# A change to a kernel

A Trainium2 kernel in raw Bass. Each change is traced through the code before it is run; then its result is given, and at the end why.

## The inputs

From the reference program:

~~~python
kernel_name = 'mk_gps_d1_gnn_r8_de25e9'
~~~

The reference program's inputs, by name, type and shape:

~~~text
x: float32 [2500, 256]
src: int32 [80000]
dst: int32 [80000]
L0_gnn_W_l: float32 [256, 256]
L0_gnn_W_r: float32 [256, 256]
L0_gnn_att: float32 [4, 64]
L0_gnn_bias: float32 [256]
L0_gnn_gamma: float32 [256]
L0_gnn_beta: float32 [256]
L0_mix_W_qk: float32 [2, 256, 256]
L0_mix_b_qk: float32 [2, 256]
L0_mix_W_v: float32 [256, 256]
L0_mix_b_v: float32 [256]
L0_mix_gamma: float32 [256]
L0_mix_beta: float32 [256]
L0_ffn_gate_w: float32 [256, 8]
L0_ffn_gate_b: float32 [8]
L0_ffn_w1: float32 [8, 256, 1024]
L0_ffn_b1: float32 [8, 1024]
L0_ffn_w2: float32 [8, 1024, 256]
L0_ffn_b2: float32 [8, 256]
~~~

## The kernel

This version passes the check below. Parts that the changes do not touch are left out, as marked.

~~~python
from contextlib import ExitStack
import concourse.bass as bass
from concourse import mybir
F32 = mybir.dt.float32
BF16 = mybir.dt.bfloat16
I32 = mybir.dt.int32
I16 = mybir.dt.int16
U32 = mybir.dt.uint32
ALU = mybir.AluOpType
ACT = mybir.ActivationFunctionType
AX = mybir.AxisListType
P = 128
NODES, DIM = 2500, 256
HEADS, HEAD = 4, 64
EDGES = 80000
TILES = -(-NODES // P)
PAD = TILES * P
LAST = NODES - (TILES - 1) * P
GROUPS = EDGES // P
SPAN = 32
PASSES = -(-NODES // SPAN)
SUBS = GROUPS + PASSES
G = 4
QUADS = SUBS // G
RUN = 8
SUBS_RUN = RUN * G
RUNS = QUADS // RUN
RING = 2 * RUN
TURNS = QUADS // RING
CHUNKS = -(-SUBS // P)
SUBS_PAD = CHUNKS * P
QUAD_EDGES = G * P
ROW = DIM + HEADS
ROW3 = 3 * DIM
HCOLS = HEAD + 1
ACC = HEADS * HCOLS
PEN = P + 1
ROWS = PEN + 2 * P
LAST_BASE = (PAD - P) // SPAN
assert GROUPS * P == EDGES and QUADS * G == SUBS and RUNS * RUN == QUADS and TURNS * RING == QUADS
BIG = 1e30
# ... lines 42 to 45 left out
CTS = [CT, CT, CT, CAP - 3 * CT]
TRASH = EXPERTS * CAP
# ... lines 48 to 53 stand in the diff
    eng.sem_inc(m.met, 1)
class Chain:
    def __init__(self, eng, sem, base):
        self.eng, self.sem, self.base, self.n = eng, sem, base, 0
    def step(self, ins, settled=None):
        self.n += 1
        ins.then_inc(self.sem, 1)
        self.eng.wait_ge(self.sem, self.base + self.n)
        if settled:
            settle(self.eng, settled)
# ... lines 64 to 67 left out
def sem_set(nc, ctx, prefix, names):
    sems = {}
    for name in names.split():
        if name[-1] == "*":
            sems[name[:-1]] = [semaphore(nc, ctx, f"{prefix}_{name[:-1]}{i}") for i in range(2)]
        else:
            sems[name] = semaphore(nc, ctx, f"{prefix}_{name}")
    return sems
def semaphore(nc, ctx, name):
    if isinstance(ctx, list):
        ctx.append(nc.alloc_semaphore(name=name))
        return ctx[-1]
    return ctx.enter_context(nc.semaphore(name))
# ... lines 81 to 84 left out
def memory(nc, ctx):
    m = Memory()
    def sb(name, shape, dt=F32):
        return ctx.enter_context(nc.sbuf_tensor(name, shape, dt))
    def dram(name, shape, dt=F32):
        return nc.dram_tensor(name, shape, dt, kind="Internal").ap()
    m.ident = sb("ident", [P, P])
    m.ones = sb("ones", [P, P])
# ... lines 93 to 96 left out
    m.xn = sb("xn_rows", [P, TILES, DIM + 1])
    m.xnt = sb("xnt_rows", [P, TILES, DIM])
    m.att_relu = sb("att_relu", [P, DIM])
    m.w_mix = sb("w_mix", [P, 2, DIM])
    m.b_mix = sb("b_mix", [1, DIM])
# ... lines 102 to 109 left out
    m.bank = [ctx.enter_context(nc.psum_tensor(f"bank{i}", [P, 512], F32)) for i in range(8)]
# ... lines 111 to 115 left out
    m.constants = ctx.enter_context(nc.semaphore("constants"))
    m.prepared = ctx.enter_context(nc.semaphore("prepared"))
    m.weights_in = [ctx.enter_context(nc.semaphore(f"weights_in{q}")) for q in range(2)]
    m.met = ctx.enter_context(nc.semaphore("met"))
    m.d_xl = dram("d_xl", (PAD, ROW))
    m.d_xr = dram("d_xr", (PAD, ROW3), BF16)
    m.d_rel = dram("d_rel", (SUBS_PAD, P), BF16)
    m.d_rows = dram("d_rows", (SUBS_PAD, ROWS))
# ... lines 124 to 140 stand in the diff
    m.w1 = sb("w1_rows", [P, 2, 2, FF])
    m.w2 = sb("w2_rows", [P, 2, FCH, DIM])
    m.b1 = sb("b1_cols", [P, 2, FCH])
    m.b2 = sb("b2_cols", [P, 2, 2])
def rstd_pool(pool, out, var, halves):
    return pool.tensor_tensor(out, var, halves, ALU.pow)
def survey(nc, ctx, m, a):
    sb = lambda name, shape, dt=F32: ctx.enter_context(nc.sbuf_tensor(name, shape, dt))
    s = sem_set(nc, m.front, "sur", "ends att blank ones ident tri ids iotas later zeros half var rstd xn aug chain "
                "wa scaled norm fixed endsps passed walkps places shifts gathered links shiftps turned turnps taken linksps tables stored "
                "xtps xt right left hi keys rest mid xr xl peak")
    FOURS = TILES // 4
# ... lines 153 to 169 left out
    turn_i = sb("n_turn_i", [PASSES, G, TILES], I32)
    diag_i = sb("n_diag_i", [P, P], I32)
    at_i = sb("n_at_i", [P, CHUNKS], I32)
    end_i = sb("n_end_i", [P, G], I32)
# ... lines 174 to 184 stand in the diff
    walk = sb("n_walk", [P, 3, CHUNKS])
    place = sb("n_place", [P, CHUNKS])
# ... lines 187 to 200 stand in the diff
    down = sb("n_down", [P, P])
    down_last = sb("n_down_last", [P, P])
# ... lines 203 to 216 left out
    st = sb("a_st", [P, 2, 4, 6])
    mv = sb("a_mv", [P, TILES, 2])
    ve = sb("a_ve", [P, TILES])
    rs = sb("a_rs", [P, TILES])
    neghalf = sb("a_neghalf", [P, 4])
    rest = sb("a_rest", [P, 2, DIM])
    xl = sb("a_xl", [P, 4, ROW])
# ... lines 224 to 230 left out
    ps_shift = m.bank[6][:, 64:64 + 2 * CHUNKS].rearrange("p (k c) -> p k c", k=2)
# ... lines 232 to 235 left out
    half = 512
    def by_sub(column):
        return column.unsqueeze(2).to_broadcast([P, CHUNKS, P])
    with nc.Block() as block:
        @block.sync
        def _(sp):
# ... lines 242 to 278 left out
            for n in range(TILES):
# ... lines 280 to 289 left out
                if n == 18:
                    sp.wait_ge(s["tables"], 2)
                    sp.dma_start(m.d_rows.rearrange("(c p) e -> p c e", p=P), rows[:, :, :]).then_inc(s["stored"], 16)
            sp.wait_ge(s["tables"], 3)
            sp.dma_start(m.links[0:1, :, :].rearrange("o k (c p) -> o (k c) p", p=P), links_t[:, :]).then_inc(s["stored"], 16)
            for r in range(4):
# ... lines 296 to 301 stand in the diff
                cols = slice(4 * b, 4 * b + 4)
                pool.wait_ge(s["var"], b + 1)
                rstd_pool(pool, rs[:, cols], ve[:, cols], neghalf[:, :]).then_inc(s["rstd"], 1)
# ... lines 305 to 308 left out
            pool.memset(m.ones[:, :], 1.0).then_inc(s["ones"], 1)
            pool.memset(m.ident[:, :], 0.0).then_inc(s["ones"], 1)
# ... lines 311 to 344 left out
        def _(dve):
# ... lines 346 to 355 left out
                dve.tensor_scalar(ve[:, 4 * b:4 * b + 4], mv[:, 4 * b:4 * b + 4, 1], LN_EPS, None, ALU.add).then_inc(s["var"], 1)
# ... lines 357 to 380 left out
                dve.tensor_copy(number[:, :], number_i[:, :]).then_inc(s["chain"], 1)
                dve.tensor_scalar(limit[:, :], number_i[:, :], float(SPAN), None, ALU.mult).then_inc(s["chain"], 1)
                dve.tensor_scalar(hit[:, :, :], turn_i[:, :, :], 0.0, None, ALU.is_equal).then_inc(s["chain"], 1)
                dve.tensor_copy(m.lane[:, :], ids[:, 0:1, 0]).then_inc(s["chain"], 1)
                dve.wait_ge(s["ends"], 16)
                dve.tensor_copy(ends[:, :], ends_i[:, :]).then_inc(s["chain"], 1)
                dve.wait_ge(s["chain"], 4)
                dve.tensor_reduce(turn[:, :], hit[:, :, :], AX.X, ALU.add).then_inc(s["chain"], 1)
                dve.tensor_scalar(quadrant[:, :], m.lane[:, :], float(SPAN), None, ALU.is_ge).then_inc(s["chain"], 1)
                dve.wait_ge(s["chain"], 7)
                dve.tensor_copy(lanes[:, :, :], turn[:, :].unsqueeze(2).to_broadcast([PASSES, G, SPAN])).then_inc(s["chain"], 1)
# ... lines 392 to 415 left out
                dve.tensor_scalar(passed[:, :], sub_i[:, :], first_at[:, 0:1], None, ALU.is_ge).then_inc(s["passed"], 1)
                dve.tensor_scalar(passed_quad[:, :], quad_i[:, :], first_at[:, 0:1], None, ALU.is_ge).then_inc(s["passed"], 1)
# ... lines 418 to 441 left out
                dve.tensor_scalar(start[:, 0, :], walk[:, 0, :], float(SPAN), None, ALU.mult).then_inc(s["chain"], 1)
                dve.tensor_scalar(start[:, 1, :], walk[:, 1, :], float(LAST_BASE), float(SPAN), ALU.min, ALU.mult).then_inc(s["chain"], 1)
                dve.tensor_scalar(start[:, 2, :], walk[:, 2, :], float(-P), 1.0, ALU.mult, ALU.add).then_inc(s["chain"], 1)
# ... lines 445 to 465 left out
                dve.tensor_copy(src[:, :, :], src_i[:, :, :]).then_inc(s["turned"], 1)
            def span_offsets():
                dve.tensor_tensor(rel[:, :, :], dst[:, :, :], by_sub(start[:, 0, :]), ALU.subtract).then_inc(s["chain"], 1)
                dve.tensor_tensor(cyc[:, :, :], dst[:, :, :], by_sub(start[:, 2, :]), ALU.add).then_inc(s["chain"], 1)
# ... lines 470 to 478 left out
                dve.tensor_tensor(cyc[:, :, :], cyc[:, :, :], inside[:, :, :], ALU.mult).then_inc(s["turned"], 1)
                dve.tensor_tensor(rel[:, :, :], dst[:, :, :], by_sub(start[:, 1, :]), ALU.subtract).then_inc(s["chain"], 1)
# ... lines 481 to 485 left out
                dve.tensor_tensor(rows[:, :, 1:P], dst[:, :, 1:P], dst[:, :, 0:P - 1], ALU.not_equal).then_inc(s["chain"], 1)
# ... lines 487 to 489 left out
                dve.tensor_tensor(single[:, :], dst[:, :, 0], dst[:, :, P - 1], ALU.is_equal).then_inc(s["chain"], 1)
                dve.tensor_tensor(same[:, 0, :], ps_shift[:, 0, :], dst[:, :, 0], ALU.is_equal).then_inc(s["chain"], 1)
                dve.tensor_tensor(same[:, 1, :], ps_shift[:, 1, :], walk[:, 0, :], ALU.is_equal).then_inc(s["chain"], 1)
# ... lines 493 to 495 left out
                dve.tensor_scalar(rows[:, :, 1:P], rows[:, :, 1:P], -BIG, None, ALU.mult).then_inc(s["chain"], 1)
# ... lines 497 to 511 left out
                dve.tensor_tensor(links[:, 0, :], single[:, :], join[:, 0:CHUNKS], ALU.mult).then_inc(s["chain"], 1)
                dve.tensor_copy(links[:, 1, :], join[:, 0:CHUNKS]).then_inc(s["chain"], 1)
                ch.n += 2
                ch.step(dve.tensor_scalar(goes_on[:, :], ps_next, inner1[:, 0:1], None, ALU.mult))
                dve.tensor_tensor(links[:, 2, :], single[:, :], goes_on[:, :], ALU.mult).then_inc(s["chain"], 1)
                dve.tensor_copy(links[:, 3, :], goes_on[:, :]).then_inc(s["chain"], 1)
# ... lines 518 to 658 left out
        def _(act):
# ... lines 660 to 671 left out
            def left_part(n):
# ... lines 673 to 675 left out
                act.copy(xl[:, n % 4, :], ps_l[:, 0:ROW]).then_inc(s["xl"], 1)
                act.wait_ge(s["xl"], n + 1)
                settle(act, m)
                act.dma_start(m.d_xl[n * P:n * P + P, :], xl[:, n % 4, :]).then_inc(stored_l[n % 4], 16)
            rows_turned(0)
            for n in range(TILES):
                if n + 1 < TILES:
                    rows_turned(n + 1)
# ... lines 684 to 813 stand in the diff
STORE_LAG = CLOSE_LAG + 4
SHARED = QUADS - WEIGH_LAG
class Quad:
# ... lines 817 to 819 left out
        self.at = self.slot % RUN
# ... lines 821 to 825 left out
    def known(self):
        return isinstance(self.k, int)
# ... lines 828 to 831 left out
def over_quads(eng, body, behind=0):
    for slot in range(RING):
        body(Quad(0, slot))
    with eng.Fori(1, TURNS - 1) as turn:
        for slot in range(RING):
            body(Quad(turn, slot))
    for slot in range(RING + behind):
        body(Quad(TURNS - 1, slot))
# ... lines 840 to 850 stand in the diff
    edge = sb("e_edge", [P, 2, G, DIM])
    score = sb("e_score", [P, 2, HEADS, SUBS_RUN])
    rows = sb("e_rows", [P, 2, ROWS])
    fwd_link = sb("e_fwd_link", [1, HEADS, SUBS_RUN + 1], BF16)
    bwd_link = sb("e_bwd_link", [1, HEADS, SUBS_RUN], BF16)
    run = sb("e_run", [P, P])
    top = sb("e_top", [P, P])
# ... lines 858 to 860 left out
    fwd = sb("e_fwd", [1, 2, HEADS, SUBS_RUN + 1])
    bwd = sb("e_bwd", [1, P + 1])
    carried = sb("e_carried", [1, 2, HEADS, SUBS_RUN])
    cols = sb("e_cols", [P, 2])
# ... lines 865 to 868 left out
    prod = sb("e_prod", [P, 2, G, HEADS, HCOLS])
# ... lines 870 to 875 stand in the diff
    ps_ends = m.bank[6][0:1, P:3 * P]
# ... lines 877 to 886 left out
    with nc.Block() as block:
        @block.sync
        def _(sp):
# ... lines 890 to 898 left out
            def load_rows(q):
# ... lines 900 to 904 left out
                sp.dma_start(rows[:, p, :], m.d_rows[subs, :].unsqueeze(0).to_broadcast([HEADS, SUBS_RUN, ROWS])).then_inc(s["rows"][p], 16)
            def store(q):
                r = q.slot % 4
                sp.wait_ge(s["acc"], q.k + 1)
                settle(sp, m)
                sp.dma_start(m.d_hist[bass.ds(q.k * P, P), :], flat(acc[:, r, :, :])).then_inc(stored[r], 16)
            def quad(q):
                if q.exists():
                    load(q)
                    if q.at == 0:
# ... lines 915 to 934 stand in the diff
                for g in range(G):
                    at = q.at * G + g
                    column = m.idx[:, q.k * G + g:q.k * G + g + 1] if q.known() else idx[p][:, at:at + 1]
                    pool.indirect_dma_start(xl[:, q.slot * G + g, :], None, m.d_xl, bass.IndirectOffsetOnAxis(
                        ap=column, axis=0)).then_inc(gathered[q.slot], 16)
            over_quads(pool, quad)
        @block.vector
# ... lines 942 to 949 stand in the diff
                if q.since(2):
# ... lines 951 to 1011 left out
                dve.tensor_tensor_scan(top[:, back], rows[:, p, 1:PEN][:, back], run[:, back], -BIG, ALU.add, ALU.max).then_inc(s["top"], 1)
# ... lines 1013 to 1040 left out
                dve.tensor_copy(cols[:, :], ps_cols).then_inc(s["cols"], 1)
# ... lines 1042 to 1062 left out
            def quad(q):
# ... lines 1064 to 1066 left out
                at = q.at if closing else None
# ... lines 1068 to 1101 left out
                if at == 1:
                    first_gap(o)
                    first_drop(o)
                if at == 2:
# ... lines 1106 to 1116 stand in the diff
                pe.wait_ge(s["sel"], q.k + 1)
                if q.since(2):
# ... lines 1119 to 1130 left out
            def turn_scores(o):
                p = o.slot // RUN
                pe.wait_ge(s["lin"], o.run + 1)
# ... lines 1134 to 1139 stand in the diff
                if o.since(RUN):
                    pe.wait_ge(s["old"], o.run)
                pe.transpose(ps_ends[:, 0:P], top[:, P - 1:P], m.ident[:, :])
                pe.transpose(ps_ends[:, P:2 * P], top[:, 0:1], m.ident[:, :]).then_inc(s["ends"], 1)
            def carry_cols(o):
# ... lines 1145 to 1148 left out
                last.then_inc(s["cols"], 1)
            def turn_tops(o):
                pe.wait_ge(s["tops"], o.run + 1)
                pe.transpose(ps_turn, tops[:, :], m.ident[:, :]).then_inc(s["topped"], 1)
            def spread_factor(o):
# ... lines 1154 to 1156 left out
                settle(pe, m)
                pe.matmul(ps_fac, selt[0:1, o.slot % 2, 0, :], f[:, :], start=True, stop=True).then_inc(s["fac"], 1)
            def sums(q):
                b = q.slot % 2
# ... lines 1161 to 1166 stand in the diff
                for g in range(G):
                    last = pe.matmul(ps_agg[b], selt[:, b, g, :], flat(prod[:, b, g, :, :]), start=(g == 0), stop=(g == G - 1))
                last.then_inc(s["agg"], 1)
            def quad(q):
                o = q.ago(RUN + q.at)
                at = q.at if o.exists() and q.since(RUN) else None
# ... lines 1173 to 1180 left out
                if q.since(CLOSE_LAG):
                    sums(q.ago(CLOSE_LAG))
                if at == 1:
# ... lines 1184 to 1189 stand in the diff
            def decay(o):
                act.wait_ge(s["drop"], 2 * o.run + 2)
                if o.since(RUN):
                    act.wait_ge(s["f"], o.run)
                act.activation(rr[:, :], drop[:, :], ACT.Exp).then_inc(s["rr"], 1)
# ... lines 1195 to 1210 left out
            def links(o):
                if o.since(RUN):
                    act.wait_ge(s["bwd"], o.run)
                    settle(act, m)
                act.copy(fwd_link[:, :, 1:SUBS_RUN + 1], spread_link(0, o)).then_inc(s["links"], 1)
                act.copy(bwd_link[:, :, :], spread_link(2, o)).then_inc(s["links"], 1)
            def quad(q):
                o = q.ago(RUN + q.at)
                closing = q.since(RUN) and o.exists()
                if q.at == 0 and closing:
                    links(o)
                if q.at == 1 and (not q.known() or q.k == RUN + 1):
# ... lines 1223 to 1230 stand in the diff
    sb = lambda name, shape, dt=F32: ctx.enter_context(nc.sbuf_tensor(name, shape, dt))
    s = sem_set(nc, m.sems, "upd", "init row den share out neg_part low_e mixps hid stats1 aggr1 var1 rstd1 turned x1 stats2 aggr2 var2 rstd2 shift norm normps normt logits gex gexed oh posps gate_chain packed placed kept scattered")
    fetched = [m.sems.enter_context(nc.semaphore(f"upd_fetched{b}")) for b in range(TILES // 4)]
    bias, gamma, beta, gate_w, gate_b = m.bias, m.gamma, m.beta, m.gate_w, m.gate_b
    FOURS = TILES // 4
    acc = sb("u_acc", [P, TILES, HEADS, HCOLS])
# ... lines 1237 to 1240 left out
    st = sb("u_st", [P, 4, 6])
# ... lines 1242 to 1247 left out
    shift = sb("u_shift", [P, TILES])
    neghalf = sb("u_neghalf", [P, 4])
# ... lines 1250 to 1254 left out
    mx = sb("u_mx", [P, TILES])
# ... lines 1256 to 1267 left out
    at = sb("u_at", [P, TILES])
# ... lines 1269 to 1279 left out
    def mix(n):
        return ps_mix[n // 4 % 2][n % 4 // 2][:, n % 2 * DIM:n % 2 * DIM + DIM]
    with nc.Block() as block:
        @block.sync
        def _(sp):
            for e in range(2):
                load_expert(sp, m, a, e, e)
            for b in range(FOURS):
                sp.wait_ge(s["x1"], 4 * b + 4)
                if b < FOURS - 1:
                    sp.dma_start(a.out[4 * b * P:(4 * b + 4) * P, :].rearrange("(t p) c -> p t c", p=P), x1[:, 4 * b:4 * b + 4, :]).then_inc(s["kept"], 16)
            full = TILES - 1
            sp.dma_start(a.out[4 * (FOURS - 1) * P:full * P, :].rearrange("(t p) c -> p t c", p=P), x1[:, 4 * (FOURS - 1):full, :]).then_inc(s["kept"], 16)
            sp.dma_start(a.out[full * P:NODES, :], x1[0:LAST, full, :]).then_inc(s["kept"], 16)
            sp.wait_ge(s["kept"], 16 * (FOURS + 1))
        @block.gpsimd
        def _(pool):
            pool.memset(neghalf[:, :], -0.5).then_inc(s["init"], 1)
            pool.memset(go_on[:, :, :], 1.0).then_inc(s["init"], 1)
            pool.memset(pack[:, :, DIM + 2:HEAD_COLS], 0.0).then_inc(s["packed"], 1)
            pool.wait_ge(s["init"], 2)
            pool.memset(go_on[:, :, 0:1], 0.0).then_inc(s["init"], 1)
            for n in range(TILES):
                pool.indirect_dma_start(acc[:, n, :, :].rearrange("p h c -> p (h c)"), None, m.d_hist,
                                        bass.IndirectOffsetOnAxis(ap=m.final[:, n:n + 1], axis=0)).then_inc(fetched[n // 4], 16)
            def roots(b, var, ve, rs, done):
                cols = slice(4 * b, 4 * b + 4)
                pool.wait_ge(s[var], b + 1)
                rstd_pool(pool, rs[:, cols], ve[:, cols], neghalf[:, :]).then_inc(s[done], 1)
            for b in range(FOURS + 1):
                if b < FOURS:
                    roots(b, "var1", ve1, rs1, "rstd1")
                if b >= 1:
                    roots(b - 1, "var2", ve2, rs2, "rstd2")
            pool.wait_ge(s["packed"], 3)
            pool.wait_ge(s["placed"], 1)
            pool.wait_ge(s["norm"], TILES)
            for n in range(TILES):
                pool.indirect_dma_start(m.d_in, bass.IndirectOffsetOnAxis(ap=place_all[:, n:n + 1], axis=0),
                                        pack[:, n, :], None).then_inc(s["scattered"], 16)
            pool.wait_ge(s["scattered"], 16 * TILES)
        @block.scalar
        def _(act):
            def lows(b):
                q = b % 2
                act.wait_ge(s["out"], b + 1)
                if b >= 2:
                    act.wait_ge(s["hid"], 2 * b - 3)
                act.activation(low[:, q, :, :], out[:, q, :, :], ACT.Relu, scale=-1.0).then_inc(s["neg_part"], 1)
                act.wait_ge(s["neg_part"], b + 1)
                act.activation(low[:, q, :, :], low[:, q, :, :], ACT.Exp, scale=-1.0).then_inc(s["low_e"], 1)
            def normals(b):
                act.wait_ge(s["shift"], b + 1)
                for n in range(4 * b, 4 * b + 4):
                    act.activation(norms[:, n, :], x1[:, n, :], ACT.Identity, bias=shift[:, n:n + 1], scale=rs2[:, n:n + 1]).then_inc(s["norm"], 1)
                for n in range(4 * b, 4 * b + 4):
                    act.wait_ge(s["normps"], n + 1)
                    if n >= 2:
                        act.wait_ge(s["logits"], n - 1)
                    act.copy(normt[:, n % 2, :], ps_t[n % 2][:, 0:DIM]).then_inc(s["normt"], 1)
            for b in range(FOURS + 3):
                if b < FOURS:
                    lows(b)
                if b >= 3:
                    normals(b - 3)
            act.wait_ge(s["gex"], 1)
            act.activation(flat(ex), flat(lg), ACT.Exp).then_inc(s["gexed"], 1)
# ... lines 1347 to 1489 left out
def experts(nc, ctx, m, a):
    sb = lambda name, shape, dt=F32: ctx.enter_context(nc.sbuf_tensor(name, shape, dt))
# ... lines 1492 to 1494 left out
    rows = [spare[r // 2][:, r % 2, :, :] for r in range(4)]
# ... lines 1496 to 1507 left out
    with nc.Block() as block:
        @block.sync
        def _(sp):
            def load_rows(e):
                if e >= 4:
                    sp.wait_ge(s["out"], (e - 3) * 2)
                for j in range(4):
                    lo = e * CAP + j * CT
                    sp.dma_start(rows[e % 4][0:CT, j, :], m.d_in[lo:lo + CT, :]).then_inc(landed[e % 4], 16)
            for e in range(4):
                load_rows(e)
            for e in range(2, EXPERTS):
                sp.wait_ge(s["y"], (e - 1) * 2)
                load_expert(sp, m, a, e, e % 2)
                if e + 2 < EXPERTS:
                    load_rows(e + 2)
            for q in range(2):
                sp.wait_ge(s["stored"][q], 64 * (EXPERTS // 2))
        @block.gpsimd
        def _(pool):
            pool.memset(yt[:, :, CAP:4 * CT], 0.0).then_inc(s["blank"], 1)
            for i, value in enumerate((0.0, 1e4, -1e4)):
                pool.memset(subst[:, i, :, :], value).then_inc(s["blank"], 1)
            for e in range(EXPERTS):
                q = e % 2
                pool.wait_ge(s["index"], 2 * e + 2)
                for j, n in enumerate(CTS):
                    if j % 2 == 0:
                        pool.wait_ge(s["out"], 2 * e + j // 2 + 1)
                    pool.indirect_dma_start(a.out, bass.IndirectOffsetOnAxis(ap=index[0:n, q, j:j + 1], axis=0), out[0:n, q, j, :], None,
                                            bounds_check=NODES - 1, oob_is_err=False).then_inc(s["stored"][q], 16)
# ... lines 1539 to 1590 left out
        def _(act):
            def keep_rows(e):
                for half in range(2):
                    act.wait_ge(s["rowst"], e * 2 + 1 + half)
                    act.copy(rowst[:, e % 2, half, :], m.bank[half][:, 0:CAP]).then_inc(s["rowsb"], 1)
            keep_rows(0)
            for e in range(EXPERTS):
                q = e % 2
                act.wait_ge(m.weights_in[q], (e // 2 + 1) * WL)
                for f in range(FCH):
                    act.wait_ge(s["up"], e * FCH + f + 1)
                    act.activation(hid[:, f, :], m.bank[2 + f % 2][:, 0:CAP], ACT.Relu, bias=b1[:, q, f:f + 1]).then_inc(s["hid"], 1)
                if e + 1 < EXPERTS:
                    keep_rows(e + 1)
                for to in range(2):
                    act.wait_ge(s["down"], e * 2 + to + 1)
                    if e >= 1:
                        act.wait_ge(s["yt"], e * 4)
                    act.activation(yt[:, to, 0:CAP], m.bank[4 + to][:, 0:CAP], ACT.Identity, bias=b2[:, q, to:to + 1]).then_inc(s["y"], 1)
        @block.vector
        def _(dve):
# ... lines 1612 to 1654 left out
def graph_block(nc, x, src, dst, W_l, W_r, att, bias, gamma, beta, W_qk, b_qk, W_v, b_v, mix_gamma, mix_beta,
                gate_w, gate_b, w1, b1, w2, b2, out):
    a = Arrays()
    a.x, a.src, a.dst, a.out = x, src, dst, out
    a.W_l, a.W_r, a.att, a.bias, a.gamma, a.beta = W_l, W_r, att, bias, gamma, beta
    a.W_qk, a.b_qk, a.W_v, a.b_v, a.mix_gamma, a.mix_beta = W_qk, b_qk, W_v, b_v, mix_gamma, mix_beta
    a.gate_w, a.gate_b, a.w1, a.b1, a.w2, a.b2 = gate_w, gate_b, w1, b1, w2, b2
    with ExitStack() as whole:
# ... lines 1663 to 1677 stand in the diff
                with ExitStack() as buffers:
                    stage(nc, buffers, m, a)
def kernel(**inputs):
# ... lines 1681 to 1686 left out
    for name in _INS:
        a = _np.ascontiguousarray(inputs[name])
        arrays[f"in_{name}_dram"] = a
        args.append(nc.dram_tensor(f"in_{name}_dram", a.shape, _mybir.dt.from_np(a.dtype), kind="ExternalInput").ap())
    args.append(nc.dram_tensor("out_0_dram", (NODES, DIM), F32, kind="ExternalOutput").ap())
# ... lines 1692 to 1694 left out
~~~

## The check

Each version is built for the chip and then run in the instruction-level simulator with its race detector on. The run must end, and the outputs must be finite and agree with the reference within bounds. A version can fail by a data race, a semaphore race, a deadlock, NaN or inf, wrong values, a read of memory that it has not written, or a refusal by the build. The simulator fills memory that was never written with NaN and refuses most reads of bytes that still belong to an earlier tile.

## Change 1, to the kernel above

~~~diff
--- before.py
+++ after.py
@@ -48,6 +48,7 @@
 HEAD_COLS = DIM + 4
 PACK = HEAD_COLS + DIM
 ZERO_ROWS = 4
+KEYS_AT = RING * G // 2
 LN_EPS = 1e-5
 CONSTANTS = 20 * 16
 def settle(eng, m):
@@ -124,17 +125,37 @@
     m.d_hist = dram("d_hist", (QUADS * P, ACC))
     m.d_in = dram("d_in", (TRASH + PAD, PACK))
     return m
-def front_memory(nc, ctx, m):
+def shared_memory(nc, ctx, m):
     def sb(name, shape, dt=F32):
         return ctx.enter_context(nc.sbuf_tensor(name, shape, dt))
-    m.w_q = sb("w_q", [P, 2, DIM])
-    m.w_v = sb("w_v", [P, 2, DIM])
-    m.bv = sb("b_v", [P, DIM])
-    m.bk_row = sb("b_k_row", [1, DIM])
+    m.ring = sb("gathered_rows", [P, RING * G, ROW])
     m.cols = sb("lambda_cols", [P, 2, 4])
-    m.keys = sb("key_rows", [P, TILES, DIM])
-    m.key_max = sb("key_max", [P, DIM])
-    m.zero = sb("zero", [P, ZERO_ROWS, PACK])
+    early = m.ring[:, 0:KEYS_AT, :].rearrange("p n c -> p (n c)")
+    late = m.ring[:, KEYS_AT + TILES:RING * G, :].rearrange("p n c -> p (n c)")
+    m.early, m.used = early, 0
+    m.keys = m.ring[:, KEYS_AT:KEYS_AT + TILES, 0:DIM]
+    at = 0
+    def take(n):
+        nonlocal at
+        at += n
+        return late[:, at - n:at]
+    m.w_q = take(2 * DIM).rearrange("p (h c) -> p h c", h=2)
+    m.w_v = take(2 * DIM).rearrange("p (h c) -> p h c", h=2)
+    m.ctxt = take(2 * (DIM + 1)).rearrange("p (h c) -> p h c", h=2)
+    m.ctx_turned = take(2 * DIM).rearrange("p (h c) -> p h c", h=2)
+    m.bv = take(DIM)
+    m.bk_row = take(DIM)[0:1, :]
+    m.key_max = take(DIM)
+def early_view(m, partitions, *shape):
+    n = 1
+    for size in shape:
+        n *= size
+    m.used += n
+    assert m.used <= KEYS_AT * ROW
+    view = m.early[0:partitions, m.used - n:m.used]
+    return view if len(shape) == 1 else view.rearrange("p (a b) -> p a b", a=shape[0])
+def front_memory(nc, ctx, m):
+    m.zero = ctx.enter_context(nc.sbuf_tensor("zero", [P, ZERO_ROWS, PACK], F32))
 def back_memory(nc, ctx, m):
     def sb(name, shape, dt=F32):
         return ctx.enter_context(nc.sbuf_tensor(name, shape, dt))
@@ -174,11 +195,11 @@
     tile_i = sb("n_tile_i", [P, TILES], I32)
     number = sb("n_number", [PASSES, 1])
     limit = sb("n_limit", [PASSES, 1])
-    junk = sb("n_junk", [PASSES, GROUPS])
+    junk = early_view(m, PASSES, GROUPS)
     below = sb("n_below", [PASSES, 2])
     first_at = sb("n_first_at", [PASSES, 1])
-    passed = sb("n_passed", [PASSES, SUBS_PAD])
-    passed_quad = sb("n_passed_quad", [PASSES, SUBS_PAD])
+    passed = early_view(m, PASSES, SUBS_PAD)
+    passed_quad = early_view(m, PASSES, SUBS_PAD)
     hit = sb("n_hit", [PASSES, G, TILES])
     turn = sb("n_turn", [PASSES, G])
     lanes = sb("n_lanes", [PASSES, G, SPAN])
@@ -187,14 +208,14 @@
     row_of = sb("n_row_of", [P, CHUNKS], I32)
     dst_i = sb("n_dst_i", [P, CHUNKS, P], I32)
     src_i = sb("n_src_i", [P, CHUNKS, P], I32)
-    dst = sb("n_dst", [P, CHUNKS, P])
-    src = sb("n_src", [P, CHUNKS, P])
+    dst = early_view(m, P, CHUNKS, P)
+    src = early_view(m, P, CHUNKS, P)
     start = sb("n_start", [P, 3, CHUNKS])
-    rel = sb("n_rel", [P, CHUNKS, P])
-    inside = sb("n_inside", [P, CHUNKS, P])
-    cyc = sb("n_cyc", [P, CHUNKS, P])
+    rel = early_view(m, P, CHUNKS, P)
+    inside = early_view(m, P, CHUNKS, P)
+    cyc = early_view(m, P, CHUNKS, P)
     rel16 = sb("n_rel16", [P, CHUNKS, P], BF16)
-    rows = sb("n_rows", [P, CHUNKS, ROWS])
+    rows = early_view(m, P, CHUNKS, ROWS)
     held = sb("n_held", [P, 2, CHUNKS + 1])
     up = sb("n_up", [P, P])
     up_first = sb("n_up_first", [P, P])
@@ -296,6 +317,7 @@
                 sp.wait_ge(stored_r[r], 16 * FOURS)
                 sp.wait_ge(stored_l[r], 16 * FOURS)
             sp.wait_ge(s["stored"], 48)
+            sp.wait_ge(m.prepared, m.zero_stored)
         @block.gpsimd
         def _(pool):
             def roots(b):
@@ -684,130 +706,6 @@
                 right_part(n)
                 middle_part(n)
                 left_part(n)
-def lambdas(nc, ctx, m, a):
-    sb = lambda name, shape, dt=F32: ctx.enter_context(nc.sbuf_tensor(name, shape, dt))
-    s = sem_set(nc, m.front, "lam", "maxps top topps shift shiftps less e ctxps ctx turnedps turned chain lam var rstd wqps wq bn mixps mix")
-    FOURS = TILES // 4
-    mx = sb("l_mx", [P, 2])
-    shift = sb("l_shift", [1, DIM])
-    ctxt = sb("l_ctxt", [P, 2, DIM + 1])
-    acc = sb("l_acc", [P, 2, DIM])
-    rz = sb("l_rz", [P, 2])
-    lam = sb("l_lam", [P, 2, DIM])
-    bn = sb("l_bn", [P, 2, DIM])
-    bv, bk_row, cols = m.bv, m.bk_row, m.cols
-    st = sb("l_st", [P, 2, 6])
-    mv = sb("l_mv", [P, 2, 2])
-    ve = sb("l_ve", [P, 2])
-    rs = sb("l_rs", [P, 2])
-    sc = sb("l_sc", [P, 2])
-    neghalf = sb("l_neghalf", [P, 2])
-    wqt = sb("l_wqt", [P, 2, DIM])
-    ps_shift = m.bank[0][:, 0:DIM]
-    with nc.Block() as block:
-        @block.sync
-        def _(sp):
-            sp.wait_ge(m.prepared, m.zero_stored)
-        @block.scalar
-        def _(act):
-            for b in range(FOURS):
-                act.wait_ge(s["less"], b + 1)
-                act.activation(m.keys[:, 4 * b:4 * b + 4, :], m.keys[:, 4 * b:4 * b + 4, :], ACT.Exp).then_inc(s["e"], 1)
-            act.wait_ge(s["ctxps"], 1)
-            for half in range(2):
-                act.copy(ctxt[:, half, :], m.bank[2 + half][:, 0:DIM + 1]).then_inc(s["ctx"], 1)
-            act.wait_ge(s["turnedps"], 1)
-            act.copy(acc[:, :, :].rearrange("p h d -> p (h d)"), m.bank[7][:, :]).then_inc(s["turned"], 1)
-        @block.gpsimd
-        def _(pool):
-            pool.memset(neghalf[:, :], -0.5).then_inc(s["rstd"], 1)
-            pool.wait_ge(s["rstd"], 1)
-            pool.wait_ge(s["var"], 1)
-            rstd_pool(pool, rs[:, :], ve[:, :], neghalf[:, :]).then_inc(s["rstd"], 1)
-        @block.vector
-        def _(dve):
-            ch = Chain(dve, s["chain"], 0)
-            dve.wait_ge(s["maxps"], 1)
-            ch.step(dve.tensor_reduce(mx[:, :], m.bank[5][:, 0:2 * P].rearrange("p (h n) -> p h n", h=2), AX.X, ALU.max))
-            dve.wait_ge(m.constants, CONSTANTS)
-            dve.tensor_tensor(mx[:, :], mx[:, :], cols[:, :, 3], ALU.add).then_inc(s["top"], 1)
-            dve.wait_ge(s["topps"], 1)
-            dve.tensor_tensor(shift[:, :], bk_row[:, :], m.bank[4][0:1, 0:DIM], ALU.subtract).then_inc(s["shift"], 1)
-            dve.wait_ge(s["shiftps"], 1)
-            for b in range(FOURS):
-                keys = m.keys[:, 4 * b:4 * b + 4, :]
-                less = dve.tensor_tensor(keys, keys, ps_shift.unsqueeze(1).to_broadcast([P, 4, DIM]), ALU.add)
-                if b < FOURS - 1:
-                    less.then_inc(s["less"], 1)
-                else:
-                    ch.step(less)
-                    dve.tensor_scalar(m.keys[:, TILES - 1, :], m.keys[:, TILES - 1, :], 0.0, None, ALU.min).then_inc(s["less"], 1)
-            dve.wait_ge(s["wqps"], 1)
-            dve.tensor_copy(wqt[:, :, :].rearrange("p h d -> p (h d)"), m.bank[6][:, :]).then_inc(s["wq"], 1)
-            dve.wait_ge(s["ctx"], 2)
-            ch.step(dve.reciprocal(rz[:, :], ctxt[:, :, DIM]))
-            dve.wait_ge(s["lam"], 1)
-            for half in range(2):
-                ch.step(dve.scalar_tensor_tensor(out=lam[:, half, :], in0=m.bank[half][:, 0:DIM],
-                                                 scalar=rz[:, half:half + 1], in1=bv[:, :], op0=ALU.mult, op1=ALU.add))
-                ch.step(dve.bn_stats(st[:, half, :], lam[:, half, :]), settled=m)
-                ch.step(dve.bn_aggr(mv[:, half, :], st[:, half, :]))
-            dve.tensor_scalar(ve[:, :], mv[:, :, 1], LN_EPS, None, ALU.add).then_inc(s["var"], 1)
-            dve.wait_ge(s["rstd"], 2)
-            ch.step(dve.tensor_tensor(sc[:, :], rs[:, :], cols[:, :, 0], ALU.mult))
-            for half in range(2):
-                ch.step(dve.tensor_scalar(lam[:, half, :], lam[:, half, :], mv[:, half, 0:1], sc[:, half:half + 1],
-                                          ALU.subtract, ALU.mult))
-                dve.tensor_scalar(bn[:, half, :], lam[:, half, :], cols[:, half, 1:2], None, ALU.add).then_inc(s["bn"], 1)
-            dve.wait_ge(s["mixps"], 1)
-            for half in range(2):
-                dve.tensor_copy(m.w_mix[:, half, :], m.bank[2 + half][:, 0:DIM]).then_inc(s["mix"], 1)
-            dve.tensor_copy(m.b_mix[:, :], m.bank[4][0:1, 0:DIM]).then_inc(s["mix"], 1)
-        @block.tensor
-        def _(pe):
-            for half in range(2):
-                last = pe.transpose(m.bank[5][:, half * P:half * P + P], m.key_max[:, half * P:half * P + P], m.ident[:, :])
-            last.then_inc(s["maxps"], 1)
-            pe.wait_ge(m.constants, CONSTANTS)
-            for half in range(2):
-                for inn in range(2):
-                    last = pe.transpose(m.bank[6][:, half * DIM + inn * P:half * DIM + inn * P + P],
-                                        m.w_q[:, inn, half * P:half * P + P], m.ident[:, :])
-            last.then_inc(s["wqps"], 1)
-            pe.wait_ge(s["top"], 1)
-            for half in range(2):
-                last = pe.matmul(m.bank[4][0:1, half * P:half * P + P], mx[:, half:half + 1], m.ident[:, :], start=True, stop=True)
-            last.then_inc(s["topps"], 1)
-            pe.wait_ge(s["shift"], 1)
-            pe.matmul(ps_shift, m.ones[0:1, :], shift[:, :], start=True, stop=True).then_inc(s["shiftps"], 1)
-            for n in range(TILES):
-                if n % 4 == 0:
-                    pe.wait_ge(s["e"], n // 4 + 1)
-                for half in range(2):
-                    last = pe.matmul(m.bank[2 + half][:, 0:DIM + 1], m.keys[:, n, half * P:half * P + P], m.xn[:, n, :],
-                                     start=(n == 0), stop=(n == TILES - 1))
-            last.then_inc(s["ctxps"], 1)
-            pe.wait_ge(s["ctx"], 2)
-            for inn in range(2):
-                for half in range(2):
-                    last = pe.transpose(m.bank[7][:, inn * DIM + half * P:inn * DIM + half * P + P],
-                                        ctxt[:, half, inn * P:inn * P + P], m.ident[:, :])
-            last.then_inc(s["turnedps"], 1)
-            pe.wait_ge(s["turned"], 1)
-            for half in range(2):
-                for inn in range(2):
-                    last = pe.matmul(m.bank[half][:, 0:DIM], acc[:, inn, half * P:half * P + P], m.w_v[:, inn, :],
-                                     start=(inn == 0), stop=(inn == 1))
-            last.then_inc(s["lam"], 1)
-            pe.wait_ge(s["bn"], 2)
-            pe.wait_ge(s["wq"], 1)
-            for inn in range(2):
-                for half in range(2):
-                    pe.matmul(m.bank[2 + inn][:, 0:DIM], wqt[:, half, inn * P:inn * P + P], bn[:, half, :],
-                              start=(half == 0), stop=(half == 1))
-            for half in range(2):
-                last = pe.matmul(m.bank[4][0:1, 0:DIM], cols[:, half, 2:3], bn[:, half, :], start=(half == 0), stop=(half == 1))
-            last.then_inc(s["mixps"], 1)
 WEIGH_LAG = RUN + 3
 CLOSE_LAG = WEIGH_LAG + 1
 SPREAD_LAG = WEIGH_LAG - 1
@@ -840,11 +738,12 @@
 def attend(nc, ctx, m, a):
     sb = lambda name, shape, dt=F32: ctx.enter_context(nc.sbuf_tensor(name, shape, dt))
     s = sem_set(nc, m.sems, "att", "init idx sel edges summed relu score lin turned run top ends heads fwd bwd carried drop cols raised tops topped diff rr f fac ex prod selt agg old acc rows* links fixed shares")
+    sl = sem_set(nc, m.sems, "lam", "chain maxps top topps shift shiftps less e ctxps ctx wqps wq turnedps turned lamps lam var rstd bn mixps mix")
     loaded = [m.sems.enter_context(nc.semaphore(f"att_loaded{r}")) for r in range(4)]
     stored = [m.sems.enter_context(nc.semaphore(f"att_stored{r}")) for r in range(4)]
     gathered = [m.sems.enter_context(nc.semaphore(f"att_gathered{r}")) for r in range(RING)]
     idx = [sb(f"e_idx{q}", [P, SUBS_RUN], I32) for q in range(2)]
-    xl = sb("e_xl", [P, RING * G, ROW])
+    xl = m.ring
     drow = sb("e_drow", [P, 4, QUAD_EDGES], BF16)
     xr = sb("e_xr", [P, 4, ROW3], BF16)
     sel = sb("e_sel", [P, 2, QUAD_EDGES], BF16)
@@ -870,6 +769,25 @@
     selt = sb("e_selt", [P, 2, G, P])
     acc = sb("e_acc", [P, 4, HEADS, HCOLS])
     old = sb("e_old", [P, HEADS, HCOLS])
+    mx = sb("l_mx", [P, 2])
+    shift = sb("l_shift", [1, DIM])
+    rz = sb("l_rz", [P, 2])
+    lam = sb("l_lam", [P, 2, DIM])
+    st = sb("l_st", [P, 2, 6])
+    mv = sb("l_mv", [P, 2, 2])
+    ve = sb("l_ve", [P, 2])
+    rs = sb("l_rs", [P, 2])
+    sc = sb("l_sc", [P, 2])
+    neghalf = sb("l_neghalf", [P, 2])
+    wqt = sb("l_wqt", [P, 2, DIM])
+    ctxt, ctx_turned = m.ctxt, m.ctx_turned
+    ps_max = m.bank[5][:, 0:2 * P]
+    ps_top = m.bank[4][0:1, 0:DIM]
+    ps_shift = m.bank[6][:, 0:DIM]
+    ps_ctx = [m.bank[4][:, 0:DIM + 1], m.bank[5][:, 0:DIM + 1]]
+    ps_wide = m.bank[6]
+    ps_lam = m.bank[4]
+    FOURS = TILES // 4
     ps_edge = [[m.bank[0], m.bank[1]], [m.bank[2], m.bank[3]]]
     ps_agg = [m.bank[4][:, 0:ACC], m.bank[5][:, 0:ACC]]
     ps_turn = m.bank[6][:, 0:P]
@@ -915,20 +833,20 @@
                         load_rows(q)
                 if q.since(STORE_LAG):
                     store(q.ago(STORE_LAG))
-            sp.wait_ge(s["init"], 1)
             over_quads(sp, quad, behind=STORE_LAG)
             for r in range(4):
                 sp.wait_ge(stored[r], 16 * (QUADS // 4))
         @block.gpsimd
         def _(pool):
-            pool.memset(fwd_link[:, :, :], -BIG).then_inc(s["init"], 1)
-            pool.memset(fwd[:, :, :, :], -BIG).then_inc(s["init"], 1)
-            pool.memset(bwd[:, :], -BIG).then_inc(s["init"], 1)
-            pool.memset(acc[:, :, :, :], 0.0).then_inc(s["init"], 1)
             def quad(q):
                 p = q.slot // RUN
                 if q.at == 0 and not q.known():
                     pool.wait_ge(s["idx"], q.run - 1)
+                if q.known() and q.k == RUN:
+                    pool.wait_ge(sl["ctxps"], 1)
+                if q.known() and q.k == RUN + 3:
+                    pool.wait_ge(sl["var"], 2)
+                    rstd_pool(pool, rs[:, :], ve[:, :], neghalf[:, :]).then_inc(sl["rstd"], 1)
                 if q.since(RING):
                     pool.wait_ge(s["prod"], q.k - RING + 1)
                 settle(pool, m)
@@ -942,8 +860,48 @@
         def _(dve):
             dve.tensor_copy(att_relu, m.att_relu[:, :]).then_inc(s["fixed"], 1)
             dve.tensor_copy(lane_up, m.lane_up[:, :]).then_inc(s["fixed"], 1)
+            dve.memset(fwd_link[:, :, :], -BIG).then_inc(s["init"], 1)
+            dve.memset(fwd[:, :, :, :], -BIG).then_inc(s["init"], 1)
+            dve.memset(bwd[:, :], -BIG).then_inc(s["init"], 1)
+            dve.memset(acc[:, :, :, :], 0.0).then_inc(s["init"], 1)
+            dve.memset(neghalf[:, :], -0.5).then_inc(sl["var"], 1)
             dve.wait_ge(s["init"], 4)
             dve.wait_ge(s["fixed"], 2)
+            lamed = Chain(dve, sl["chain"], 0)
+            def key_tops():
+                dve.wait_ge(m.constants, CONSTANTS)
+                dve.wait_ge(sl["maxps"], 1)
+                lamed.step(dve.tensor_reduce(mx[:, :], ps_max.rearrange("p (h n) -> p h n", h=2), AX.X, ALU.max))
+                dve.tensor_tensor(mx[:, :], mx[:, :], m.cols[:, :, 3], ALU.add).then_inc(sl["top"], 1)
+                dve.wait_ge(sl["topps"], 1)
+                dve.tensor_tensor(shift[:, :], m.bk_row[:, :], ps_top, ALU.subtract).then_inc(sl["shift"], 1)
+            def keys_less():
+                dve.wait_ge(sl["shiftps"], 1)
+                for b in range(FOURS):
+                    keys = m.keys[:, 4 * b:4 * b + 4, :]
+                    less = dve.tensor_tensor(keys, keys, ps_shift.unsqueeze(1).to_broadcast([P, 4, DIM]), ALU.add)
+                    if b < FOURS - 1:
+                        less.then_inc(sl["less"], 1)
+                    else:
+                        lamed.step(less)
+                        dve.tensor_scalar(m.keys[:, TILES - 1, :], m.keys[:, TILES - 1, :], 0.0, None, ALU.min).then_inc(sl["less"], 1)
+            def lambda_rows():
+                dve.wait_ge(sl["ctx"], 2)
+                lamed.step(dve.reciprocal(rz[:, :], ctxt[:, :, DIM]))
+                dve.wait_ge(sl["lamps"], 1)
+                for half in range(2):
+                    lamed.step(dve.scalar_tensor_tensor(out=lam[:, half, :], in0=ps_lam[:, half * DIM:half * DIM + DIM],
+                                                        scalar=rz[:, half:half + 1], in1=m.bv, op0=ALU.mult, op1=ALU.add))
+                    lamed.step(dve.bn_stats(st[:, half, :], lam[:, half, :]), settled=m)
+                    lamed.step(dve.bn_aggr(mv[:, half, :], st[:, half, :]))
+                dve.tensor_scalar(ve[:, :], mv[:, :, 1], LN_EPS, None, ALU.add).then_inc(sl["var"], 1)
+            def lambda_normal():
+                dve.wait_ge(sl["rstd"], 1)
+                lamed.step(dve.tensor_tensor(sc[:, :], rs[:, :], m.cols[:, :, 0], ALU.mult))
+                for half in range(2):
+                    lamed.step(dve.tensor_scalar(lam[:, half, :], lam[:, half, :], mv[:, half, 0:1], sc[:, half:half + 1],
+                                                 ALU.subtract, ALU.mult))
+                    dve.tensor_scalar(lam[:, half, :], lam[:, half, :], m.cols[:, half, 1:2], None, ALU.add).then_inc(sl["bn"], 1)
             def select(q):
                 r, b = q.slot % 4, q.slot % 2
                 dve.wait_ge(loaded[r], (q.of(4) + 1) * 32)
@@ -1106,11 +1064,69 @@
                     less_tops(o)
                 if live:
                     scores(q)
+                if q.known() and q.k == RUN - 1:
+                    lambda_rows()
+                if q.known() and q.k == CLOSE_LAG:
+                    lambda_normal()
+            key_tops()
             for k in range(2):
                 select(Quad(0, k))
+            keys_less()
             over_quads(dve, quad, behind=CLOSE_LAG)
         @block.tensor
         def _(pe):
+            def key_tops():
+                for half in range(2):
+                    last = pe.transpose(ps_max[:, half * P:half * P + P], m.key_max[:, half * P:half * P + P], m.ident[:, :])
+                last.then_inc(sl["maxps"], 1)
+                pe.wait_ge(sl["top"], 1)
+                for half in range(2):
+                    last = pe.matmul(ps_top[:, half * P:half * P + P], mx[:, half:half + 1], m.ident[:, :], start=True, stop=True)
+                last.then_inc(sl["topps"], 1)
+                pe.wait_ge(sl["shift"], 1)
+                pe.matmul(ps_shift, m.ones[0:1, :], shift[:, :], start=True, stop=True).then_inc(sl["shiftps"], 1)
+            def contexts(b):
+                pe.wait_ge(sl["e"], b + 1)
+                for n in range(4 * b, 4 * b + 4):
+                    for half in range(2):
+                        last = pe.matmul(ps_ctx[half], m.keys[:, n, half * P:half * P + P], m.xn[:, n, :], start=(n == 0), stop=(n == TILES - 1))
+                if b == FOURS - 1:
+                    last.then_inc(sl["ctxps"], 1)
+            def query_weights():
+                pe.wait_ge(sl["less"], FOURS)
+                for half in range(2):
+                    for inn in range(2):
+                        last = pe.transpose(ps_wide[:, half * DIM + inn * P:half * DIM + inn * P + P],
+                                            m.w_q[:, inn, half * P:half * P + P], m.ident[:, :])
+                last.then_inc(sl["wqps"], 1)
+            def turn_contexts():
+                pe.wait_ge(sl["ctx"], 2)
+                pe.wait_ge(sl["wq"], 1)
+                for inn in range(2):
+                    for half in range(2):
+                        last = pe.transpose(ps_wide[:, inn * DIM + half * P:inn * DIM + half * P + P],
+                                            ctxt[:, half, inn * P:inn * P + P], m.ident[:, :])
+                last.then_inc(sl["turnedps"], 1)
+            def lambda_rows():
+                pe.wait_ge(sl["turned"], 1)
+                for half in range(2):
+                    for inn in range(2):
+                        last = pe.matmul(ps_lam[:, half * DIM:half * DIM + DIM], ctx_turned[:, inn, half * P:half * P + P], m.w_v[:, inn, :],
+                                         start=(inn == 0), stop=(inn == 1))
+                last.then_inc(sl["lamps"], 1)
+            def mix_weights():
+                pe.wait_ge(sl["bn"], 2)
+                pe.wait_ge(s["old"], 1)
+                for inn in range(2):
+                    for half in range(2):
+                        last = pe.matmul(ps_wide[:, inn * DIM:inn * DIM + DIM], wqt[:, half, inn * P:inn * P + P], lam[:, half, :],
+                                         start=(half == 0), stop=(half == 1))
+                last.then_inc(sl["mixps"], 1)
+            def mix_row():
+                pe.wait_ge(sl["mix"], 1)
+                for half in range(2):
+                    last = pe.matmul(ps_wide[0:1, 0:DIM], m.cols[:, half, 2:3], lam[:, half, :], start=(half == 0), stop=(half == 1))
+                last.then_inc(sl["mixps"], 1)
             def edges(q):
                 r, b = q.slot % 4, q.slot % 2
                 pe.wait_ge(loaded[r], (q.of(4) + 1) * 32)
@@ -1134,6 +1150,8 @@
                 if o.since(RUN):
                     pe.wait_ge(s["diff"], o.run)
                     pe.wait_ge(s["old"], o.run)
+                if o.known() and o.k == 0:
+                    pe.wait_ge(sl["turned"], 1)
                 pe.transpose(ps_turn, flat(score[:, p, :, :]), m.ident[:, :]).then_inc(s["turned"], 1)
             def take_ends(o):
                 pe.wait_ge(s["top"], o.run + 1)
@@ -1161,6 +1179,8 @@
                 pe.wait_ge(s["selt"], q.k + 1)
                 if q.since(2):
                     pe.wait_ge(s["acc"], q.k - 1)
+                if q.known() and q.k == 0:
+                    pe.wait_ge(sl["var"], 2)
                 pe.wait_ge(s["prod"], q.k + 1)
                 if q.known() and q.k >= SHARED:
                     pe.wait_ge(s["shares"], q.k - SHARED + 1)
@@ -1184,6 +1204,23 @@
                     take_ends(o)
                 if at == 2:
                     carry_cols(o)
+                if q.known():
+                    if 1 <= q.k <= FOURS:
+                        contexts(q.k - 1)
+                    if q.k == 2:
+                        query_weights()
+                    if q.k == FOURS + 1:
+                        turn_contexts()
+                    if q.k == FOURS + 2:
+                        lambda_rows()
+                    if q.k == CLOSE_LAG + 1:
+                        mix_weights()
+                    if q.k == CLOSE_LAG + 2:
+                        mix_row()
+                    if q.k == RING - 1:
+                        pe.wait_ge(sl["mix"], 2)
+                        settle(pe, m)
+            key_tops()
             over_quads(pe, quad, behind=CLOSE_LAG)
         @block.scalar
         def _(act):
@@ -1223,8 +1260,24 @@
                     next_sources(q)
                 if q.at == 2 and closing:
                     decay(o)
+                if q.known() and q.k == CLOSE_LAG + 2:
+                    act.wait_ge(sl["mixps"], 1)
+                    act.copy(m.w_mix[:, :, :].rearrange("p h d -> p (h d)"), ps_wide[:, :]).then_inc(sl["mix"], 1)
+                if q.known() and q.k == CLOSE_LAG + 3:
+                    act.wait_ge(sl["mixps"], 2)
+                    act.copy(m.b_mix[:, :], ps_wide[0:1, 0:DIM]).then_inc(sl["mix"], 1)
                 if q.since(WEIGH_LAG):
                     weights(q.ago(WEIGH_LAG))
+            for b in range(FOURS):
+                act.wait_ge(sl["less"], b + 1)
+                act.activation(m.keys[:, 4 * b:4 * b + 4, :], m.keys[:, 4 * b:4 * b + 4, :], ACT.Exp).then_inc(sl["e"], 1)
+            act.wait_ge(sl["wqps"], 1)
+            act.copy(wqt[:, :, :].rearrange("p h d -> p (h d)"), ps_wide[:, :]).then_inc(sl["wq"], 1)
+            act.wait_ge(sl["ctxps"], 1)
+            for half in range(2):
+                act.copy(ctxt[:, half, :], ps_ctx[half]).then_inc(sl["ctx"], 1)
+            act.wait_ge(sl["turnedps"], 1)
+            act.copy(ctx_turned.rearrange("p h d -> p (h d)"), ps_wide[:, :]).then_inc(sl["turned"], 1)
             act.wait_ge(s["init"], 4)
             over_quads(act, quad, behind=WEIGH_LAG)
 def node_update(nc, ctx, m, a):
@@ -1663,15 +1716,15 @@
         m = memory(nc, whole)
         m.sems = whole
         with ExitStack() as front:
-            front_memory(nc, front, m)
-            m.front = []
-            for stage in (survey, lambdas):
-                with ExitStack() as buffers:
-                    stage(nc, buffers, m, a)
-        nc.clear_and_free_semaphores(m.front)
-        nc.all_engine_barrier()
-        with ExitStack() as buffers:
-            attend(nc, buffers, m, a)
+            shared_memory(nc, front, m)
+            with ExitStack() as buffers:
+                front_memory(nc, buffers, m)
+                m.front = []
+                survey(nc, buffers, m, a)
+            nc.clear_and_free_semaphores(m.front)
+            nc.all_engine_barrier()
+            with ExitStack() as buffers:
+                attend(nc, buffers, m, a)
         with ExitStack() as back:
             back_memory(nc, back, m)
             for stage in (node_update, experts):
~~~

### Trace

1. Inventory by hunk.
- `KEYS_AT = 64 // 2 = 32`.
- `shared_memory` makes `m.ring` [P, 64, 260]. Keys are rows 32..51. Late views hold w_q, w_v, ctxt, ctx_turned, bv, bk_row and key_max. `early_view` carves rows 0..31. `front_memory` keeps only `zero`.
- Survey moves junk, passed, passed_quad, dst, src, rel, inside, cyc and rows into early views. Its sync block gains a wait on `m.prepared`.
- `lambdas` is removed.
- `attend` gains the semaphores `sl`, uses `xl = m.ring`, adds the l_ buffers, and uses views of banks 4, 5 and 6.
- sync loses its `init` wait. gpsimd loses its memsets and gains waits at k = 8 and 11. DVE gains the memsets and lambda functions. PE gains seven functions and guards. ACT gains a prologue and two copies.
- The driver nests `attend` inside the shared stack and has one survey stage.

2. Sizes. TILES 20, SUBS 704, CHUNKS 6, ROWS 129 + 256 = 385. Early: 625 + 7·768 + 6·385 = 625 + 5376 + 2310 = 8311, under 8320. Late has 12·260 = 3120 elements and takes 512 + 512 + 514 + 512 + 256·3 = 2818. Views with shape give [P, a, b], and `bk_row` is [1, 256]. Early, keys and late are disjoint, so nothing in survey aliases.

3. Space. Survey gains 65 KiB of ring and sheds about 27 KiB of front buffers and 33 KiB of its own. Attend already had `e_xl` of the same size and gains about 5 KiB (lam, wqt, shift). Printed attend buffers come to roughly 115 KiB, with persistent xn and xnt near 40 KiB. The full totals cannot be formed.

4. Does the new `sp.wait_ge(m.prepared, m.zero_stored)` have its value? It was read in a later stage and is now read in the sync body, the first body of survey. The line that sets `m.zero_stored` is left out. If it is set in a later-traced body, the build would fail. This stays a residual risk.

5. Do gathers overwrite live ring bytes? Slot k writes rows 4k..4k+3.
- Slots 0..7 cover rows 0..31, early data. Survey's sync waits `stored` 48 for rows, and `nc.all_engine_barrier()` follows.
- Slots 8..12 cover the keys. Pool waits `sl["ctxps"]` at k = 8. That comes from the last matmul of contexts(4); each contexts call waited on `e`, which followed `less`. TensorE matmuls complete in program order, so every key read is done.
- Slot 13 is late 0..1039 (w_q, w_v, part of ctxt), slot 14 is 1040..2079, slot 15 the tail with key_max. Pool waits `sl["var"]` 2 at k = 11, ahead of them. The ve instruction follows the DVE waits on `ctx` and `lamps` and the reads of rz and bv. `lamps` follows `turned`, `wq`, and the reads of ctxt and ctx_turned. bk_row and key_max were read in key_tops. Closed.

6. Constants. PE no longer waits `m.constants` before reading w_q. It waits `less` 5, and DVE waited CONSTANTS before any of those increments. w_v comes later on the same path.

7. Prologue deadlock? ACT blocks on `ctxps` (PE k = 5) and `turnedps` (PE k = 6) before it enters its quads. The ACT quad body does links at k = 8, next_sources at 9, decay at 10 and weights from k = 11, so quads 0..7 have no ACT work.
- PE: key_tops needs DVE `top` and `shift`, both in DVE key_tops, before select. k = 1 waits `e` 1, which needs keys_less, and that needs only `shiftps`. k = 2 waits `less` 5. k = 6 waits `ctx` 2 and `wq` 1. k = 7 waits `turned`.
- DVE lambda_rows sits after scores(7), and PE edges(7) precedes PE's lambda_rows. `select` has run two quads ahead.
- Pool at 8 needs PE k = 5, and DVE reaches k = 7 on gathers 0..7. No cycle.

8. Banks 4 and 5. ps_max (5) is read before `top`, and ps_top (4) before `shift`. contexts(0) starts both groups; no printed instruction starts another in either bank until stop at n = 19. ACT copies both, then PE writes ps_lam in bank 4 after `turned`. Half 0 finishes both matmuls before half 1's start clears bits; its data stays. DVE reads under `lamps`. The first sums at k = 12 writes bank 4 and waits `sl["var"]` 2. Bank 5's last reader was seen through `ctx` 2.

9. Bank 6 early. ps_shift is read by all five subtractions, and query_weights waits `less` 5. ACT's copy gives `wq`, then turn_contexts writes, then ACT's copy gives `turned`, and turn_scores for run 0 at k = 9 waits for it. Ordered.

10. Bank 6 in the mix phase. mix_weights at k = 13 writes all 512 columns after `old` 1 and `bn` 2. Run 0's ps_turn and ps_ends traffic is at k = 8..11. Is `old` the last reader? turn_scores waits both `diff` and `old` of the previous run. Printed less_tops is called under at == 2, k = 10. The instruction raising `old` is left out, as are some bank assignments, ps_fac's included. If ps_fac is in bank 6 and written per quad, it would collide; the name and the per-run `old` guard suggest once per run. Not decidable from the lines.
Next: ACT k = 14 waits `mixps` 1 and copies; PE mix_row at k = 14 waits `mix` 1; ACT k = 15 waits `mixps` 2; PE k = 15 waits `mix` 2 before run 1's turn_scores at k = 17.

11. Cycles in that phase. PE k = 14 runs sums(2) first, needing prod 3, hence ACT weights(2) at ACT k = 13, earlier than the mix copy. ACT k = 14 needs only PE k = 13. PE k = 15 runs sums(3), needing weights(3) at ACT k = 14. ACT k = 15 needs PE k = 14. `bn` comes at DVE k = 12 and needs `rstd` from pool k = 11, which needs DVE k = 7. Closed.

12. Semaphore counts. `var`: memset 1, ve 2, both DVE and in order. `rstd`: one increment, wait 1. `mix` 1 and 2 and `mixps` 1 and 2 are single-engine. `init` 4 is now all DVE; ACT waits 4 before writing fwd_link, and DVE waits 4 itself. sync's removed wait guarded no printed read: store waits `acc`. The chain `lamed` uses its own semaphore, and every call is in turn 0, outside `Fori`. `sl` adds about two dozen semaphores to the long-lived set while survey's are freed.

13. Arithmetic. lam in place replaces bn, with a chained step before the second op; PE reads after `bn` 2. cols 0, 1, 2, 3 play the same roles as before. ACT copies of fp32 PSUM, and pool `pow` on SBUF, are legal. bn_stats still has its settled step. Values should match.

14. Weighing. No printed line gives a fault. The riskiest new access is the gather into ring rows that held keys and weights, closed by `pool.wait_ge(sl["ctxps"], 1)` and `pool.wait_ge(sl["var"], 2)`. What remains are the unseen `zero_stored` assignment, the space total and the unseen users of bank 6. A pass is forecast.

Verdict before the run: it passes the check (chance of passing: 73 in 100).

### Result

The version passed the check. It also gave the right result on a Trainium2 chip.

## Why change 1 passed

A near version failed with a data race:

~~~text
PsumBankConflict: PSUM bank conflict (core 0): PE WRITE(bank6) and the earlier Activation READ(bank6) both use PSUM bank 6, partitions 0-31, and nothing orders them: the earlier instruction is Activation instruction #220 and engine PE is only synchronized with Activation instructions through #219.
Prior Instruction I-6662 : ACT TensorCopy wait:S[lam_mixps]>=2 out=[dt.float32@b_mix_set:[[256, 1], [1, 256]]] in=[dt.float32@bank6_set:[[512, 1], [1, 256]]]  update:S[lam_mix]++1
[cut]
~~~

From that version to this one:

~~~diff
--- before.py
+++ after.py
@@ -1153,6 +1153,4 @@
                 if o.known() and o.k == 0:
                     pe.wait_ge(sl["turned"], 1)
-                if o.known() and o.k == RUN:
-                    pe.wait_ge(sl["mix"], 2)
                 pe.transpose(ps_turn, flat(score[:, p, :, :]), m.ident[:, :]).then_inc(s["turned"], 1)
             def take_ends(o):
@@ -1216,8 +1214,11 @@
                     if q.k == FOURS + 2:
                         lambda_rows()
+                    if q.k == CLOSE_LAG + 1:
+                        mix_weights()
                     if q.k == CLOSE_LAG + 2:
-                        mix_weights()
-                    if q.k == CLOSE_LAG + 3:
                         mix_row()
+                    if q.k == RING - 1:
+                        pe.wait_ge(sl["mix"], 2)
+                        settle(pe, m)
             key_tops()
             over_quads(pe, quad, behind=CLOSE_LAG)
@@ -1260,6 +1261,4 @@
                 if q.at == 2 and closing:
                     decay(o)
-                if q.since(WEIGH_LAG):
-                    weights(q.ago(WEIGH_LAG))
                 if q.known() and q.k == CLOSE_LAG + 2:
                     act.wait_ge(sl["mixps"], 1)
@@ -1268,4 +1267,6 @@
                     act.wait_ge(sl["mixps"], 2)
                     act.copy(m.b_mix[:, :], ps_wide[0:1, 0:DIM]).then_inc(sl["mix"], 1)
+                if q.since(WEIGH_LAG):
+                    weights(q.ago(WEIGH_LAG))
             for b in range(FOURS):
                 act.wait_ge(sl["less"], b + 1)
~~~

The weakest place is the handover of bank 6 from the mix back to the run work. ACT reads `ps_wide[0:1, 0:DIM]` into `m.b_mix` at k = 15, and PE's next printed write there is `ps_turn` at k = 17. PE executes `if q.k == RING - 1: pe.wait_ge(sl["mix"], 2)` at k = 15, in the peeled first turn, so the read is complete first.

The near version placed that wait under `o.known() and o.k == RUN` inside `turn_scores`. Run 1 is turned at q.k = 17, which `over_quads` traces inside `eng.Fori(1, TURNS - 1)`, where `k` is a register expression. `known()` is then false. In the peeled first turn `o.k` is 0, and in the last it is far above 8, so the wait was never emitted. The message fits: instruction I-6662 is the `b_mix` copy, Activation #220, and PE was synchronized only through #219. The PE write is likely `turn_scores` of run 1; the message does not name its instruction.

The rule comes from the message and from the PSUM page: two engines on one bank and quadrant need an ordering.

Earlier uses of bank 6 are held by `less` 5, `wq`, `turned`, `old` 1 and `mix` 1.

The trace in hindsight. Step 10 decided it with "PE k = 15 waits `mix` 2 before run 1's turn_scores at k = 17". It did not say why the wait stands in the peeled turn. Step 4 rested on the left-out assignment of `m.zero_stored`, step 3 on a total that could not be formed, and step 10 on the unseen increment of `old` and the unseen bank of `ps_fac`. The pass shows that the build accepts the space and the wait value, and that the checker finds no conflict in bank 6. The chip's right result agrees with that but does not prove that no race exists there.

To carry over. When a one-time phase borrows a PSUM bank from a loop with peeled turns, check that the guard of the handback wait is true in some traced turn. A guard on a known index emits nothing where the index is a loop register.
